# A change to a kernel

A Trainium2 kernel in raw Bass. Each change is traced through the code before it is run; then its result is given, and at the end why.

## The inputs

From the reference program:

~~~python
kernel_name = 'mk_cond_seq_d4_seqx_r4_b946c6'
~~~

The reference program's inputs, by name, type and shape:

~~~text
x: float32 [4, 512, 256]
cond_1024: float32 [4, 256]
L0_cond_norm1_w: float32 [256]
L0_cond_film1_w: float32 [256, 512]
L0_cond_film1_b: float32 [512]
L0_cond_q_w: float32 [256, 256]
L0_cond_q_b: float32 [256]
L0_cond_k_w: float32 [256, 256]
L0_cond_k_b: float32 [256]
L0_cond_v_w: float32 [256, 256]
L0_cond_v_b: float32 [256]
L0_cond_proj_w: float32 [256, 256]
L0_cond_proj_b: float32 [256]
L0_cond_norm2_w: float32 [256]
L0_cond_film2_w: float32 [256, 512]
L0_cond_film2_b: float32 [512]
L0_cond_mlp_w1: float32 [256, 1024]
L0_cond_mlp_b1: float32 [1024]
L0_cond_mlp_w2: float32 [1024, 256]
L0_cond_mlp_b2: float32 [256]
L1_cond_mat_qkv_w: float32 [768, 256]
L1_cond_q_bias: float32 [256]
L1_cond_v_bias: float32 [256]
L1_cond_scale_mul: float32 [1, 16, 1, 1]
L1_cond_proj_w: float32 [256, 256]
L1_cond_proj_b: float32 [256]
L1_cond_ada_w: float32 [1536, 256]
L1_cond_ada_b: float32 [1536]
L1_cond_fc1_w: float32 [1024, 256]
L1_cond_fc1_b: float32 [1024]
L1_cond_fc2_w: float32 [256, 1024]
L1_cond_fc2_b: float32 [256]
L2_cond_Wqkv: float32 [256, 768]
L2_cond_bqkv: float32 [768]
L2_cond_Wproj: float32 [256, 256]
L2_cond_bproj: float32 [256]
L2_cond_W1: float32 [256, 1024]
L2_cond_b1: float32 [1024]
L2_cond_W2: float32 [1024, 256]
L2_cond_b2: float32 [256]
L2_cond_Wt: float32 [256, 1536]
L2_cond_bt: float32 [1536]
L2_cond_g1: float32 [256]
L2_cond_be1: float32 [256]
L2_cond_g2: float32 [256]
L2_cond_be2: float32 [256]
L3_cond_ln_g: float32 [256]
L3_cond_ln_b: float32 [256]
L3_cond_Wg: float32 [256, 256]
L3_cond_bg: float32 [256]
L3_cond_Wb: float32 [256, 256]
L3_cond_bb: float32 [256]
L3_cond_Wqkv: float32 [768, 256]
L3_cond_bqkv: float32 [768]
L3_cond_Wp: float32 [256, 256]
L3_cond_bp: float32 [256]
L3_cond_W1: float32 [1024, 256]
L3_cond_b1: float32 [1024]
L3_cond_W2: float32 [256, 1024]
L3_cond_b2: float32 [256]
~~~

## The kernel

This version passes the check below. Parts that the changes do not touch are left out, as marked.

~~~python
from contextlib import ExitStack
import concourse.bass as bass
from concourse import mybir
F32 = mybir.dt.float32
F32R = mybir.dt.float32r
ALU = mybir.AluOpType
ACT = mybir.ActivationFunctionType
AX_X = mybir.AxisListType.X
LAYERS, BATCH, TOK, DIM, HID = 4, 4, 512, 256, 1024
HEADS, HD = 16, 16
P = 128
CH = DIM // P
TT = TOK // P
MT = HID // P
UNITS = HEADS // 4
JOBS = LAYERS * BATCH
TICKS = UNITS * TT
LEAD = 6
SHIFT_BACK = 4
RING = 7
PROBS = 12
BLK = 64
KS = BLK - 1
EPS = (1e-6, 1e-6, 1e-5, 1e-5)
SCALE = (DIM ** -0.5, 1.0, HD ** -0.5, 1.0)
C_Q, C_K, C_V, C_B1, C_MB, C_G, C_BE, N_COL = 0, 2, 4, 6, 14, 22, 26, 30
R_PB, R_FB, R_LB, POST_ROWS = 0, DIM, 2 * DIM, 3 * DIM
GATE_ROWS = 2 * DIM
LAYER_ROWS = POST_ROWS + GATE_ROWS
R_QK, R_SM, HEAD_ROWS = 0, 2 * DIM, 2 * DIM + HEADS
def layer(j):
    return j // BATCH
def batch(j):
    return j % BATCH
def multi(j):
    return layer(j) > 0
def bounded(j):
    return layer(j) == 1
def paired(kind, u):
    return layer(u // UNITS) == (1 if kind == "scores" else LAYERS - 1)
def direct(j):
    return layer(j) in (0, LAYERS - 1)
CODE = {"s": "scores", "m": "max", "a": "av", "t": "shift", "g": "gmax", "u": "shift1", "K": "stack", "C":
        "crow", "h": "hT1", "q": "q", "k": "k", "v": "v", "Q": "qktok", "Z": "qkss", "R": "qkroot", "I": "qkrs", "N":
        "qknorm", "o": "oT1", "O": "oT2", "p": "proj", "b": "stat1", "n": "norm1", "B": "stat2", "M": "norm2", "H":
        "hT2", "f": "fc1", "G": "gelu", "e": "fc2a", "d": "fc2", "r": "modrow", "c": "mod", "y": "gate", "Y": "gateout",
        "X": "gatecast", "F": "gatefix", "lm": "load_mod", "lg": "load_gate", "lr": "load_rows", "lq": "load_qkv", "lp":
        "load_wp", "lf": "load_w1", "ld": "load_w2", "wq": "split_qkv", "wp": "split_wp", "wf": "split_w1", "wd":
        "split_w2", "V": "vones", "i": "bias", "S": "scores0", "z": "soft0", "P": "pT0", "E": "headscale", "L": "fold",
        "T": "final", "W": "store", "A": "base", "D": "centre"}
def sequence(kind):
    jobs, ffn, many = range(JOBS), range(JOBS - BATCH), range(BATCH, JOBS)
    units, layers, gated = range(UNITS * BATCH, UNITS * JOBS), range(LAYERS), range(1, LAYERS)
    places = {"scores": (units, 16), "av": (units, TT), "stack": (units, 1), "shift": (units[UNITS * BATCH:], 2),
              "crow": (units[:UNITS * BATCH], 1), "load_gate": (gated, 1), "gate": (gated, 1), "gateout": (gated, 1),
              "gatecast": (many, 1), "oT1": (many, TT), "oT2": (many, CH), "hT2": (ffn, CH), "fc1": (ffn, MT),
              "gelu": (ffn, 2), "fc2a": (ffn, 2), "fc2": (ffn, 2), "norm2": (jobs[:-1], 1), "fold": (range(1), 2),
              "headscale": (range(1, 2), 1), "base": (jobs[-1:], 2), "centre": (jobs[-1:], TT), "load_rows": (layers, 1)}
    if kind == "max":
        return [(u, i if paired("max", u) else i ^ 1) for u in units[UNITS * BATCH:] for i in range(16)]
    if kind in ("load_mod", "modrow", "mod"):
        return [(l, i) for l in layers for i in range(mod_rows(l))]
    if kind in ("load_w1", "load_qkv"):
        first = (0, 2, 3, 1) if kind == "load_w1" else (0, 2, 1)
        return [(l, i) for l in layers for i in (sorted(first) if l else first)]
    if kind == "bias":
        return [(j, 0) for j in (0, 1, 2, 3, 12, 13, 15, 14)]
    if kind == "vones":
        return [(j, 0) for l in (1, LAYERS - 1) for j in (BATCH * l, BATCH * l + 1)]
    if kind in ("scores0", "soft0", "pT0"):
        return [(j, t) for j in range(BATCH) for t in range(TT)]
    if kind in ("qktok", "qkss", "qknorm"):
        return [(j, t) for j in many[:BATCH] for t in range(TT)]
    if kind in ("qkroot", "qkrs", "gmax", "shift1"):
        return [(j, i) for j in many[:BATCH] for i in range({"gmax": 16, "shift1": 2}.get(kind, 1))]
    if kind in ("final", "store", "gatefix"):
        return [(j, i) for j in jobs[-BATCH:] for i in range(1 if kind == "gatefix" else TT)]
    if kind.startswith(("load", "split")) and kind not in places:
        return [(l, i) for l in layers for i in range({"qkv": 3, "wp": 1}.get(kind.split("_")[1], 4))]
    there, n = places.get(kind, (jobs, 1 if kind in ("stat1", "norm1", "stat2") else 2))
    return [(a, i) for a in there for i in range(n)]
def mod_rows(l):
    return 2 if l < LAYERS - 1 else 1
TURNS = (
    "lf b wq lm n lq2 r c wq h2 b q2 wq L lm k2 v lq lp lf n lf v",
    "S2 ld z2 h2 lf S2 wp wf L z2 P r P3 lr i k c q wf2 wd p i p B lm k lm q wf b M r v",
    "S2 z H2 S2 c v P ld z ld n wd f3 G z ld f h r z wd P h P2 E wd e2 q k f2 G f2 p k q p B lq3 lp b M",
    "S4 z d z H v H d v z2 G n f4 h i P4 h e2 b n q k f G c f3 wq K2 q k p",
    "S4 C p i z B z3 wq v2 K h d P3 h V d wq P Q2 Z Q Z Q Z M Z R I C N4 p2 H2 v B v q k K lg q k f3 g C2 g f G g5 "
    "b g3 lf e2 g5 wp g M n G f lf f2 u2 f h2 H V",
    "s3 d2 s6 Q Z Q K s5 a2 Z s6 K Q Z H Q Z R I a2 N s4 v N3 v y q k C lm s4 a q k s5 a2 s g2 s2 g a s g5 f4 G a "
    "wf s3 g s b g e g2 s4 e s g s g s wf g K a s2 g C s3 a2 u n s3 u G f4 a ld a ld s6 wd d h2 d s C s",
    "s2 wd a2 s6 Q o Z Q s4 o3 Z Q O Z Q wf O a Z s R s p2 s6 a3 s4 I N2 s a B s6 N2 a M a q k q H Y k v H v g2 s4 "
    "a g2 b s4 f wf g s G g f3 wd g lr g3 a2 g6 e s6 wd e s6 a2 n s2 u2 f4 G r s6 lf d h d h s4 a4",
    "s6 X Q o3 c o Z s4 a2 s6 K Q2 Z O s2 Z s2 Q lf O C Z ld a R a ld s3 I s p X p v N2 s N s5 a2 B s4 N K a2 M s4 "
    "v q K k q H2 r k a s3 g2 f2 wq G g4 C f2 g3 s g2 a s2 e K g s g s3 a g s3 a g s4 wq b g e f4 C G C a u s5 n wq "
    "u d lq s4",
    "s2 a3 s6 lm o a K s4 o3 h C K2 d O2 h lq2 a2 s4 C s2 p2 s6 a k s6 B a2 s4 M q c q H k H b a2 lg s5 G s f4 v2 a "
    "m5 s e s m2 s K s2 a s m s m a s5 C2 s e s2 m s m2 K X a m4 s2 C G f4 m6 a2 n lp K2 s2 t2 d s m s2 m2 a X s",
    "s K2 m2 s m a s m2 s3 o4 s m2 s d s m s m3 h2 a t m2 t s m a s3 m3 q O2 k s4 p2 m6 a2 m s3 v B m s4 m y s2 m2 "
    "s2 a M s2 t2 q H s m3 k H s m3 a2 m s3 m K s a s3 m3 K f4 G m2 Y m2 a2 s m s m wp t2 e s2 b m s3 X e s m s2 wf "
    "m2 a s3 m3 f2 G f2 lf2 m2 a m2 s3 m a v t2 m s K s2 a m K X s3 n m2 a s2",
    "s m3 d s m3 wf m2 d a s m2 s2 m h o2 h o2 lr a ld2 t2 s m2 s2 m O2 q k wd s3 m s m a p m3 s3 lf p m s m s2 m a "
    "s m2 wd m B s3 q a s2 m2 s2 a t s3 M m2 t wf k H a m3 K2 s3 v H m2 lf m s v s m s2 m2 a s2 m2 s m a s2 m s lm "
    "b m2 G f4 t wf m4 t a2 s6 e s ld2 s m4 a2 n wd m s m s3 e s m s m3 f4 t G wd t K m4 a2 s6 d m4 s2 d",
    "s2 m3 s K a2 s3 m3 r o h o2 h o s m2 s a m2 s2 t2 a m2 s2 m2 O q O s3 m k p m s3 m2 p s2 m4 a2 m2 s B s3 q k s "
    "t2 lg s2 m a X s m s4 K2 a M m5 H v H c m s3 m a s2 m2 a s3 m3 v m3 s2 m f4 t2 G m3 s a2 s5 m b e s2 m3 s e m3 "
    "s3 a2 m3 lq m s2 f n f3 m2 G m2 t K t a s2 a m5 s wq K d s5",
    "s d s m2 s3 lq a m s3 m2 a m s m3 s h o4 wq h a2 t2 s2 m2 lq m2 O2 q k p m3 s3 p wq s2 m s m2 a s2 m s m2 V B "
    "a s4 m s q k M s4 t X a2 t s2 m4 H v H m2 s m s2 a s m2 s a m3 K s3 v s2 m4 f4 m4 G K t2 a2 s5 m b s e m4 s2 "
    "a2 s4 m2 n e m4 s m f4 t2 G m3 s a m s m2 s2 a m2 s4 d h2 m4 K2 d s",
    "s3 m2 a2 m s m s4 o4 m s m t2 a2 s3 m3 V q O2 k m s3 p s2 m4 q p s m2 s3 a m s m s2 m a s3 B m2 s v a t2 s M s "
    "m3 K2 s k H y H m Y m s2 a m s3 m2 a s3 m2 s a G m6 f4 v m3 s m2 e b s4 t2 a2 s3 m3 e s2 m2 s2 n a s2 m2 s m a "
    "m5 s f4 t m4 t a2 m2 G m s3 K d s5",
    "s K d lp s lr X s m4 a s m s m a s m s4 o3 h o h m2 t2 a2 s2 wp m4 O q O i s2 m2 k s2 F m s a s m5 p2 s2 m2 s "
    "m a m s4 m a t2 s B s a m3 s M s2 q K2 T k T s3 m a m2 s3 m2 X a s b s m3 s2 v2 m s2 T m a t n t K s m s W s2 "
    "m2 W2 a m s m2 s4 m a m2 s3 m2 a s2 m2 h m3 s a t2 m s2 T m2 s2 a m s3 m2 a",
    "s m2 s2 m a s m F s m s m a m s3 i m s o3 K s3 m2 a s2 W t2 m2 h o m4 a m2 q O2 m3 k p2 s m2 s3 a B s3 m3 q k "
    "t s3 m t a m2 s2 m M s v s2 m2 s2 a m s m s2 m a m s2 m s m2 a s m2 s m a s K m K s2 m2 t a t i m2 s2 T3 m s m "
    "a s2 m4 v m W3 X s2 m s m2 s m a m s3 m K m a i s t2 m s m s2 m2 s2 m2 a T m2 s3 m2 a",
    "s2 m3 a s m2 s3 o3 W o F s2 m t2 a s2 m4 s O2 a s3 m4 s p m2 s m s2 K p m s m s m s a s t s2 t a s B s2 m4 a "
    "s4 M a m2 s3 m2 T2 a s m2 T s2 m2 s m2 s X s a s2 t2 W3 s3 a s3 a s5 a s2 a s6 a F T s3 a2 A a o A W o3 W O2 "
    "p2 B D2 W2 D2 T2 W T2",
    )
def plan_steps():
    turn = {kind: iter(sequence(kind)) for kind in CODE.values()}
    plan = []
    for token in " ".join(TURNS).split():
        code = token.rstrip("0123456789")
        for _ in range(int(token[len(code):] or 1)):
            plan.append((CODE[code], *next(turn[CODE[code]])))
    return plan
PLAN = plan_steps()
RINGED = ("hT1", "v", "qktok", "q", "k", "max", "shift", "gmax", "shift1", "oT1", "oT2", "proj", "hT2", "fc1",
          "fc2a", "fc2", "gate", "modrow", "mod", "pT0", "fold", "scores", "scores0")
NTH, USE, USES = {}, {}, []
_count = {}
for _s in PLAN:
    _count[_s[0]] = _count.get(_s[0], 0) + 1
    NTH[_s] = _count[_s[0]]
    if _s[0] in RINGED:
        USE[_s] = len(USES)
        USES.append(_s)
TMP_BEFORE, _last = {}, {}
for _s in PLAN:
    if _s[0] in ("proj", "fc2a", "fc2"):
        if _s[0] == "proj" and direct(_s[1]):
            continue
# ... lines 149 to 151 left out
PIECES = [s for s in PLAN if s[0].startswith("split")]
EARLY = [("split_qkv", 0, i) for i in range(3)] + [("split_wp", 0, 0)] + [("hT1", 0, i) for i in range(CH)]
WARM, WARM_Q = 12, 5
READ_BEFORE, _read, _other = {}, {}, False
for _s in PLAN:
    if _s[0] in ("gelu", "qktok") and _s[2] == 0:
        READ_BEFORE[_s] = _read.get("fc2" if _s[0] == "qktok" else "q")
        assert _read.get("open", _s[0]) == _s[0], _s
        _read["open"] = _s[0]
    if _s[0] == "fc2":
        _read["fc2"] = _s
    if _s[0] in ("q", "k") and layer(_s[1]) == 1 or _s == ("modrow", 0, 1):
        _read["q"] = _s
    if _s[0] == "fc2" and _s[2] == 1 or _s[0] in ("q", "k") and _s[2] == 1 and layer(_s[1]) == 1 and _other:
        _read.pop("open", None)
    if _s[2] == 1 and _s[0] in ("q", "k"):
        _other = not _other
POST_READ, _reader = {}, None
for _s in PLAN:
    if _s[0] in ("hT2", "oT2") and _s[2] == 0:
        POST_READ[_s] = _reader
    if _s[0] == "fc1" or _s[0] == "proj" and multi(_s[1]):
        _reader = _s
def nth(kind, a, i=0):
    return NTH[(kind, a, i)]
def use(kind, a, i=0):
    return USE[(kind, a, i)] + 1
def cond_blocks_kernel(nc, x, cond, cols, rows, wqkv, wp, w1, w2, wmod, wgate, out):
    x_v = x.rearrange("b (t p) d -> p b t d", p=P)
    out_v = out.rearrange("b (t p) d -> p b t d", p=P)
    with ExitStack() as ctx:
        def sb(name, shape, dt=F32):
            return ctx.enter_context(nc.sbuf_tensor(name, shape, dt))
        def over(name, shape):
            return nc.alloc_sbuf_tensor_at(name, shape, F32, offset=nc.sbuf_base - 4 * shape[1] * shape[2])
        def rounded(name, shape, back):
            return nc.alloc_sbuf_tensor_at(name, shape, F32R, offset=nc.sbuf_base - back)
        def sem(name):
            return ctx.enter_context(nc.semaphore(name))
        X = sb("X", [P, BATCH * TT, DIM])
        unit = sb("unit", [P, P], F32R)
        ident = unit[:, :].bitcast(F32)
# ... lines 194 to 218 left out
        tok1 = over("tok1", [P, TT, DIM])
        tok2 = sb("tok2", [P, TT, DIM])
        hT_h = sb("hT_h", [P, CH, TOK], F32R)
        hT_l = sb("hT_l", [P, CH, TOK], F32R)
        hT_f = over("hT_f", [P, CH, TOK])
        postT_h = sb("postT_h", [P, CH, TOK], F32R)
        postT_l = sb("postT_l", [P, CH, TOK], F32R)
        postT_f = over("postT_f", [P, CH, TOK])
        sq = sb("sq", [P, TOK])
        mrow = sq[0:BATCH, :]
        condE = sq[:, 0:CH * BATCH].rearrange("p (c b) -> p c b", c=CH)
        qh = sb("qh", [P, 2, TOK], F32R)
        ql = sb("ql", [P, 2, TOK], F32R)
        kh = sb("kh", [P, 2, TOK], F32R)
        kl = sb("kl", [P, 2, TOK], F32R)
        SQ = [sb(f"SQ{i}", [P, 2, TOK], F32R) for i in range(4)]
        SK = [sb(f"SK{i}", [P, 2, TOK], F32R) for i in range(4)]
        VW = HEADS * (HD + 1)
        V, folded_h = [], []
# ... lines 238 to 261 left out
        def folded_v(b):
            return folded_h[b % 2][:, :, 0:DIM], (folded_l1 if b % 2 else folded_l0)[:, :, :]
        nm0, nb0, sum0, rc0 = [small[:, n, :] for small in [sb("small", [P, 4, TT])] for n in range(4)]
        grow = nc.dram_tensor("gate_rows", (LAYERS - 1, BATCH, GATE_ROWS), F32, kind="Internal").ap()
        AVB = ctx.enter_context(nc.psum_tensor("AVB", [P, TOK], F32))
        rings = ctx.enter_context(nc.psum_tensor("rings", [P, RING * TOK], F32))
        ring = [rings[:, TOK * i:TOK * i + TOK] for i in range(RING)]
        def double(kind, a, i):
            first = USE[(kind, a, i - i % 2)]
            return paired(kind, a) and USE[(kind, a, i - i % 2 + 1)] == first + 1 and first % RING < RING - 1
        def two_banks(kind, a, i):
            first = USE[(kind, a, i)] % RING
            return rings[:, TOK * first:TOK * first + 2 * TOK].rearrange("p (n k) -> p n k", n=2)
        def bank(kind, a, i=0):
            return ring[USE[(kind, a, i)] % RING]
        kinds = sorted({s[0] for s in PLAN if not s[0].startswith("load") and s[0] not in ("stack", "crow", "store", "gelu", "gateout", "gatecast", "gatefix", "fold")})
        done = {k: sem("done_" + k) for k in kinds}
        pe_ring = sem("pe_ring")
# ... lines 280 to 315 left out
        def STACK_IN(u):
            return 16 * 6 * ((u - UNITS * BATCH) // 4 + 1)
        def GATE_IN(j):
            return 16 * ((j - BATCH) // 2 + 1)
        def SHIFT_IN(u):
            return 16 * 2 * ((u - UNITS * BATCH) // 4 + 1)
        def slot_free(eng, u):
            if u - 4 >= UNITS * BATCH:
                eng.wait_ge(pe_ring, use("scores", u - 4, 4 * TT - 1))
        def unit_job(u):
            return u // UNITS
        def wcond(l):
            return condS if l in (1, 2) else condT
        parts_of = {"split_qkv": (wqkv_h, wqkv_l), "split_wp": (wp_h, wp_l), "split_w1": (w1_h, w1_l)}
        def part(which, kind, i):
            w = w2_h if kind == "split_w2" else parts_of[kind][0]
            if which:
                w = w2_l if kind == "split_w2" else parts_of[kind][1]
            return w[:, 2 * i:2 * i + 2, :] if kind == "split_w2" else w[:, :, DIM * i:DIM * (i + 1)]
        def piece(kind, a, i):
            n = PIECES.index((kind, a, i))
            if n < len(first_in):
                where = gT_f[:, n, :] if n < MT // 2 else probs[:, n, :]
                return where.rearrange("p (c n) -> p c n", c=CH)
            return raw[:, :, :]
        block = ctx.enter_context(nc.Block())
        @block.sync
        def _(sp):
# ... lines 344 to 347 left out
            for kind, a, i in PLAN:
                if (kind, a, i) == ("load_mod", 0, 0):
                    continue
                if kind in ("load_qkv", "load_wp", "load_w1", "load_w2"):
# ... lines 352 to 359 left out
                    got = raw_in if n >= len(first_in) else first_in[n]
                    sp.dma_start(piece(*step), src.rearrange("(c p) n -> p c n", p=P)).then_inc(got, 16)
                    if (kind, a, i) == ("load_qkv", 0, 2):
                        sp.dma_start(X[:, TT:2 * TT, :], x_v[:, 1]).then_inc(x_in[1], 16)
                    if (kind, a, i) == ("load_w1", 0, 3):
                        for b in range(2, BATCH):
                            sp.dma_start(X[:, b * TT:(b + 1) * TT, :], x_v[:, b]).then_inc(x_in[b], 16)
                        sp.dma_start(rowh[:, :], rows[LAYERS * LAYER_ROWS:].partition_broadcast(P)).then_inc(rows_in, 16)
                elif kind == "load_rows":
                    if a > 0:
                        sp.wait_ge(y2, nth("fc2", a * BATCH - 1, 1))
                    r = a * LAYER_ROWS
                    sp.dma_start(rowp[:, :], rows[r:r + POST_ROWS].partition_broadcast(P)).then_inc(in_rowp, 16)
                elif kind == "load_mod":
                    if a > 0 and i == 0:
                        sp.wait_ge(pe_ring, use("modrow", a - 1, mod_rows(a - 1) - 1 if a > 1 else 0))
                    elif a > 0:
                        sp.wait_ge(pe_ring, use("modrow", a, 0))
                    if (a, i) == (2, 0):
                        sp.wait_ge(pe_ring, use("gate", 1))
                    elif a == 3:
                        sp.wait_ge(pe_ring, use("gate", 2))
                    dst = qk[:, 0:2, :] if (a, i) == (0, 1) else wmod_s
                    src = wmod[a, :, 2 * DIM * i:2 * DIM * (i + 1)]
                    sp.dma_start(dst[:, :, :], src.rearrange("(c p) n -> p c n", p=P)).then_inc(in_mod[i], 16)
                elif kind == "load_gate":
                    sp.wait_ge(pe_ring, use("modrow", a, mod_rows(a) - 1))
                    if a > 1:
                        sp.wait_ge(grow_out, 16 * (a - 1))
                    sp.dma_start(wmod_s[:, :, :], wgate[a - 1].rearrange("(c p) n -> p c n", p=P)).then_inc(in_gate, 16)
                    r = a * LAYER_ROWS + POST_ROWS
                    sp.dma_start(rowg[:, :], rows[r:r + GATE_ROWS].partition_broadcast(BATCH)).then_inc(in_rowg, 16)
                elif kind == "gateout":
                    sp.wait_ge(done["gate"], nth("gate", a))
                    sp.dma_start(grow[a - 1], rowg[:, :]).then_inc(grow_out, 16)
                elif kind == "gatecast":
                    sp.wait_ge(grow_out, 16 * layer(a))
                    if a - 2 >= BATCH and layer(a - 2) < LAYERS - 1:
                        sp.wait_ge(done["fc2"], nth("fc2", a - 2, 1))
                    elif a - 2 >= BATCH:
                        sp.wait_ge(done["final"], nth("final", a - 2, TT - 1))
# ... lines 401 to 404 left out
                elif kind == "stack":
# ... lines 406 to 410 left out
                    for stack, parts in ((SQ[a % 4], (qh, ql, qh)), (SK[a % 4], (kh, kh, kl))):
                        for r, part in enumerate(parts):
                            src = part[2 * HD * g:2 * HD * g + 2 * HD, :, :]
                            sp.dma_start(stack[r:P:4, :, :].bitcast(F32), src.bitcast(F32)).then_inc(stacked[a % 4], 16)
                elif kind == "crow":
                    sp.wait_ge(done["shift1"], nth("shift1", unit_job(a), 1))
# ... lines 417 to 438 left out
        def _(pe):
# ... lines 440 to 452 left out
            def product(out, stationary, moving, first, last):
                (sh, sl), (mh, ml) = stationary, moving
                pe.matmul(out, sh, mh, start=first, stop=False)
                pe.matmul(out, sh, ml, start=False, stop=False)
                return pe.matmul(out, sl, mh, start=False, stop=last)
# ... lines 458 to 461 left out
            for kind, a, i in PLAN:
                o = claim(kind, a, i) if kind in RINGED else None
                mm = None
                if (kind, a, i) == ("q", 0, 0):
                    for _ in range(WARM_Q):
                        pe.matmul(o[:, :], SK[0][:, 0, 0:P], SK[0][:, 0, :], start=True, stop=True)
                if kind in ("q", "k", "qktok", "v"):
                    pe.wait_ge(done["hT1"], nth("hT1", a, 0))
                    part = {"q": 0, "k": 1, "qktok": 1, "v": 2}[kind]
                    pe.wait_ge(done["split_qkv"], nth("split_qkv", layer(a), part))
                if kind == "modrow":
                    pe.wait_ge(in_mod[i], 16 * (a + 1))
                    pe.wait_ge(cond_ready, 1)
                    src = qk[:, 0:2, :] if (a, i) == (0, 1) else wmod_s
                    for c in range(CH):
                        mm = pe.matmul(o[0:BATCH, :], wcond(a)[:, c, :], src[:, c, :],
                                       start=(c == 0), stop=(c == CH - 1))
                elif kind == "mod":
                    pe.wait_ge(done["modrow"], nth("modrow", a, i))
                    for m in range(4):
                        mm = pe.transpose(o[:, BATCH * m:BATCH * (m + 1)], mrow[:, m * P:(m + 1) * P],
                                          ident[0:BATCH, 0:BATCH])
                elif kind == "gate":
                    pe.wait_ge(in_gate, 16 * a)
                    pe.wait_ge(cond_ready, 1)
                    for c in range(CH):
                        mm = pe.matmul(o[0:BATCH, :], wcond(a)[:, c, :], wmod_s[:, c, :],
                                       start=(c == 0), stop=(c == CH - 1))
                elif kind in ("hT1", "hT2"):
                    src = tok1 if kind == "hT1" else tok2
                    norm = "norm1" if kind == "hT1" else "norm2"
                    pe.wait_ge(done[norm], nth(norm, a))
# ... lines 494 to 550 left out
                elif kind == "av":
# ... lines 552 to 557 left out
                    for n in range(4):
                        pe.wait_ge(done["scores"], 4 * t + n + 1)
                        h = 4 * g + n
                        mm = pe.matmul(AVB[32 * n:32 * n + 32, :], V[j % 2][:, i, (HD + 1) * h:(HD + 1) * h + 32],
                                       probs[:, (4 * t + n) % PROBS, :],
                                       start=(i == 0), stop=(i == TT - 1))
                    mm.then_inc(pe_av, 1)
                    continue
                elif kind == "scores0":
# ... lines 567 to 588 left out
                elif kind == "proj" and not multi(a):
                    pe.wait_ge(done["pT0"], nth("pT0", a, TT - 1))
                    pe.wait_ge(done["v"], nth("v", a, 1))
                    for t in range(2):
# ... lines 593 to 600 left out
                elif kind == "oT2":
                    if a == JOBS - 1:
                        for t in range(2):
                            pe.wait_ge(done["oT1"], nth("oT1", a, 2 * i + t))
                            for c in range(CH):
                                mm = pe.transpose(o[:, DIM * c + t * P:DIM * c + (t + 1) * P],
                                                  tok2[:, 2 * i + t, c * P:(c + 1) * P], ident[:, :])
                        mm.then_inc(pe_ring, 1)
                        continue
                    pe.wait_ge(done["oT1"], nth("oT1", a, TT - 1))
# ... lines 611 to 623 left out
                elif kind == "fc1":
                    pe.wait_ge(done["split_w1"], nth("split_w1", layer(a), i // 2))
                    for c in range(CH):
                        pe.wait_ge(done["hT2"], nth("hT2", a, c))
                        mm = product(o[:, :], [w[:, c, i * P:(i + 1) * P] for w in (w1_h, w1_l)],
                                     [h[:, c, :] for h in (postT_h, postT_l)], c == 0, c == CH - 1)
                elif kind in ("fc2a", "fc2"):
                    h = int(kind == "fc2")
                    for t in range(2):
                        tok = (2 * i + t) * P
                        for m in range(MT // 2):
                            if i == 0 and t == 0:
                                pe.wait_ge(g_lo, (nth("gelu", a, h) - 1) * (MT // 2) + m + 1)
                                pe.wait_ge(done["split_w2"], nth("split_w2", layer(a), 2 * h + m // 2))
                            mm = product(o[:, t * DIM:(t + 1) * DIM], [x[:, m, tok:tok + P] for x in (gT_h, gT_l)],
                                         [w[:, h * MT // 2 + m, :] for w in (w2_h, w2_l)], m == 0, m == MT // 2 - 1)
                if mm is not None:
                    mm.then_inc(pe_ring, 1)
        @block.scalar
        def _(act):
# ... lines 644 to 646 left out
            for kind, a, i in PLAN:
                if kind.startswith("split") and (kind, a, i) not in EARLY:
# ... lines 649 to 651 left out
                    if a > 0:
                        last = {"split_qkv": [("q", a * BATCH - 1, 1), ("k", a * BATCH - 1, 1), ("v", a * BATCH - 1, 1)][i % 3]
                                if a != 2 or i == 2 else ("qktok", a * BATCH - 1, TT - 1), "split_wp": ("proj", a * BATCH - 1, 1),
                                "split_w1": ("fc1", a * BATCH - 1, 2 * i + 1),
                                "split_w2": ("fc2a" if i < 2 else "fc2", a * BATCH - 1, 1)}[kind]
                        act.wait_ge(pe_ring, use(*last))
                    act.activation(part(0, kind, i), piece(kind, a, i), ACT.Copy).then_inc(w_hi, 1)
                elif kind == "headscale":
                    act.wait_ge(clip_ready, 1)
                    act.activation(smrow[:, :], smrow[:, :], ACT.Exp)
                    act.activation(raised, raised, ACT.Exp).then_inc(done[kind], 1)
                elif kind == "modrow":
                    act.wait_ge(pe_ring, use(kind, a, i))
                    if i > 0 or a > 0:
                        act.wait_ge(pe_ring, use("mod", a, 0) if i > 0 else use("mod", a - 1, mod_rows(a - 1) - 1))
                    act.activation(mrow[:, :], bank(kind, a, i)[0:BATCH, :], ACT.Copy
                                   ).then_inc(done[kind], 1)
                elif kind in ("hT1", "hT2"):
                    l, b, second = layer(a), batch(a), kind == "hT2"
                    act.wait_ge(pe_ring, use(kind, a, i))
                    act.wait_ge(done["mod"], nth("mod", l, min(int(second), mod_rows(l) - 1)))
                    n = 2 * second + i
                    if not second and a > 0 and i == 0:
                        act.wait_ge(pe_ring, use("v", a - 1, 1))
                    if second and i == 0 and POST_READ[(kind, a, i)]:
                        act.wait_ge(pe_ring, use(*POST_READ[(kind, a, i)]))
# ... lines 678 to 683 left out
                elif kind == "v":
# ... lines 685 to 691 left out
                    if multi(a):
                        if layer(a) in (1, LAYERS - 1) and batch(a) < 2 and i == 0:
                            act.wait_ge(done["vones"], nth("vones", a))
                        for t in range(2):
                            dst = V[a % 2][:, 2 * i + t, 0:VW].rearrange("p (h e) -> p h e", e=HD + 1)[:, :, 0:HD]
                            ins = act.activation(dst, src[:, t * DIM:(t + 1) * DIM].rearrange("p (h d) -> p h d", d=HD),
                                                 ACT.Copy)
                        ins.then_inc(done["v"], 1)
                    else:
                        act.activation(folded_v(a)[0][:, 2 * i:2 * i + 2, :],
                                       src[:, :].rearrange("p (t d) -> p t d", t=2), ACT.Copy).then_inc(hi_v0, 1)
                elif kind == "qkss":
                    t = nth(kind, a, i) - 1
                    act.wait_ge(done["qktok"], t + 1)
                    if t >= 1:
                        act.wait_ge(done["qkss"], t)
                    if (a, i) == (2 * BATCH - 1, 0):
                        act.wait_ge(pe_ring, use("mod", 2, 0))
                    act.activation(sq[:, :], qk[:, i, :], ACT.Square).then_inc(sq_ready, 1)
                elif kind == "qkroot":
                    act.wait_ge(ss_ready, nth(kind, a))
                    act.activation(rs[:, :, :], ss[:, :, :], ACT.Sqrt).then_inc(done[kind], 1)
                elif kind in ("q", "k"):
                    l = layer(a)
                    act.wait_ge(pe_ring, use(kind, a, i))
                    col = (C_Q if kind == "q" else C_K) + i
                    if a > BATCH:
                        for g in range(UNITS):
                            act.wait_ge(stacked[g], STACK_IN(UNITS * (a - 1) + g))
                    elif a > 0:
                        act.wait_ge(pe_ring, use("scores0", a - 1, TT - 1))
                    hi = qh if kind == "q" else kh
                    if l == 1:
                        act.activation(hi[:, i, :], bank(kind, a, i)[:, :], ACT.Copy).then_inc(hi_qk[kind], 1)
                    else:
                        act.activation(hi[:, i, :], bank(kind, a, i)[:, :], ACT.Identity,
                                       bias=colv[:, l, col:col + 1]).then_inc(hi_qk[kind], 1)
                elif kind == "scores" and not (double(kind, a, i) and i % 2):
# ... lines 730 to 733 left out
                    elif n == 0:
                        act.wait_ge(pe_ring, use("pT0", BATCH - 1, TT - 1))
                    elif n == 4:
                        act.wait_ge(pe_ring, use("proj", BATCH - 1, 1))
                    if two:
                        act.activation(probs[:, n % PROBS:n % PROBS + 2, :], two_banks(kind, a, i), ACT.Exp,
                                       scale=SCALE[layer(unit_job(a))]).then_inc(done["scores"], 2)
                    else:
                        act.activation(probs[:, n % PROBS, :], bank(kind, a, i)[:, :], ACT.Exp,
                                       scale=SCALE[layer(unit_job(a))]).then_inc(done["scores"], 1)
                elif kind == "scores0":
                    t = nth("scores0", a, i) - 1
                    act.wait_ge(nb_ready, t + 1)
                    if t >= TT:
                        act.wait_ge(pe_ring, use("pT0", a - 1, i))
                        act.wait_ge(done["soft0"], nth("soft0", a - 1, i))
                    act.activation(probs[:, i, :], bank(kind, a, i)[:, :], ACT.Exp, bias=nb0[:, i:i + 1],
                                   scale=SCALE[0], accum_out=sum0[:, i:i + 1]).then_inc(exp0, 1)
                elif kind == "pT0":
# ... lines 753 to 755 left out
                    act.activation(pT_h[:, :, i * P:(i + 1) * P],
                                   bank(kind, a, i)[:, :].rearrange("p (k q) -> p k q", k=TT),
                                   ACT.Copy).then_inc(hi_in[kind], 1)
                elif kind == "av" and i == TT - 1:
                    act.wait_ge(pe_av, nth("av", a, i))
# ... lines 761 to 763 left out
                    if g == 0 and j == BATCH:
                        act.wait_ge(pe_ring, use("proj", j - 1, 1))
                    act.activation(oU[:, g, :], AVB[:, :], ACT.Copy).then_inc(unit_out, 1)
                elif kind == "oT2":
                    l = layer(a)
# ... lines 769 to 783 left out
                elif kind == "gelu":
                    for m in range(i * MT // 2, (i + 1) * MT // 2):
                        act.wait_ge(pe_ring, use("fc1", a, m))
                        if m == 0 and READ_BEFORE[(kind, a, i)]:
                            act.wait_ge(pe_ring, use(*READ_BEFORE[(kind, a, i)]))
                        if m == MT // 2:
                            act.wait_ge(pe_ring, use("fc2a", a, 1))
                        elif m == 0 and a > 0:
                            act.wait_ge(pe_ring, use("fc2", a - 1, 1))
                        elif m == 0:
                            act.wait_ge(done["split_w1"], nth("split_w1", 0, 3))
                            act.wait_ge(done["split_wp"], 1)
                        col = C_B1 + m
                        for dst in (gT_f, gT_h):
                            ins = act.activation(dst[:, m % (MT // 2), :], bank("fc1", a, m)[:, :], ACT.Gelu,
                                                 bias=colv[:, layer(a), col:col + 1])
                        ins.then_inc(done["fc1"], 1)
        @block.vector
        def _(dve):
            n_seq = [0]
            def link(ins):
                n_seq[0] += 1
                ins.then_inc(dve_seq, 1)
                dve.wait_ge(dve_seq, n_seq[0])
# ... lines 808 to 821 left out
            for kind, a, i in PLAN:
# ... lines 823 to 834 left out
                elif kind == "mod":
                    l, q, n = a, a % 2, 2 * i
                    dve.wait_ge(pe_ring, use(kind, a, i))
                    if l >= 2:
                        dve.wait_ge(done["hT2"], nth("hT2", (l - 1) * BATCH - 1, CH - 1))
                    if nth(kind, a, i) > 1:
                        dve.wait_ge(done["mod"], nth(kind, a, i) - 1)
                    mb = colv[:, l, C_MB + 4 * i:C_MB + 4 * i + 4].unsqueeze(2).to_broadcast([P, 4, BATCH])
                    link(nc.vector.tensor_tensor(modr[:, :, :], bank(kind, a, i)[:, 0:4 * BATCH].rearrange(
# ... lines 844 to 850 left out
                    link(nc.vector.tensor_tensor(sc, sc, be, ALU.mult))
                    nc.vector.tensor_tensor(modb[:, q, n:n + 2, :], sc, sh, ALU.add).then_inc(done["mod"], 1)
                elif (kind, a, i) in EARLY and kind == "hT1":
                    dve.wait_ge(hi_in[kind], nth(kind, a, i))
                    nc.vector.tensor_tensor(hT_l[:, i, :], hT_f[:, i, :], hT_h[:, i, :].bitcast(F32), ALU.subtract
                                            ).then_inc(done[kind], 1)
                elif kind == "split_wp" and a == 0:
                    dve.wait_ge(pe_ring, use("fold", 0, 1))
                    dve.wait_ge(in_rowp, 16)
                    nc.vector.tensor_tensor(rowp[:, R_PB:R_PB + DIM], bank("fold", 0, 1)[:, 0:DIM], rowp[:, R_PB:R_PB + DIM],
                                            ALU.add).then_inc(done[kind], 1)
                elif (kind, a, i) == ("split_qkv", 0, 2):
                    dve.wait_ge(pe_ring, use("fold", 0, 0))
                    folded = bank("fold", 0, 0)[:, :].rearrange("p (c d) -> p c d", c=CH)
                    link(nc.vector.tensor_copy(part(0, kind, i), folded))
# ... lines 866 to 880 left out
                elif kind == "gate":
                    dve.wait_ge(pe_ring, use(kind, a))
                    dve.wait_ge(in_rowg, 16 * a)
                    nc.vector.tensor_tensor(rowg[:, :], bank(kind, a)[0:BATCH, :], rowg[:, :], ALU.add
                                            ).then_inc(done["gate"], 1)
                elif kind in ("stat1", "stat2") and not (kind == "stat2" and a == JOBS - 1):
                    w = int(kind == "stat2")
# ... lines 888 to 892 left out
                    else:
                        dve.wait_ge(done["fc2"], nth("fc2", a - BATCH, 1))
                    if nth(kind, a) > 1:
                        dve.wait_ge(rstd2 if w else rstd1, nth(kind, a) - 1)
# ... lines 897 to 930 left out
                elif kind == "norm2":
# ... lines 932 to 935 left out
                    elif a > 0:
                        dve.wait_ge(pe_ring, use("hT2", a - 1, CH - 1))
                    for t in range(TT):
                        if l == 0:
# ... lines 940 to 1073 left out
                elif kind == "oT1":
                    dve.wait_ge(pe_ring, use(kind, a, i))
                    if i == 0 and layer(a - 1) < LAYERS - 1:
                        dve.wait_ge(pe_ring, use("hT2", a - 1, CH - 1))
                    elif i == 0:
                        dve.wait_ge(out_sem, 16 * nth("final", a - 1, TT - 1))
# ... lines 1080 to 1107 left out
                elif kind in ("proj", "fc2a", "fc2"):
# ... lines 1109 to 1116 left out
                    if kind == "fc2":
                        dve.wait_ge(done["fc2a"], nth("fc2a", a, i))
                        nc.vector.tensor_tensor(dst, src, dst, ALU.add).then_inc(y2, 1)
                    else:
                        nc.vector.tensor_tensor(dst, src, rowp[:, off:off + DIM].unsqueeze(1).to_broadcast([P, 2, DIM]),
                                                ALU.add).then_inc(y1 if kind == "proj" else done["fc2a"], 1)
        @block.gpsimd
        def _(pool):
            n_seq = [0]
            def link(ins):
                n_seq[0] += 1
                ins.then_inc(pool_seq, 1)
                pool.wait_ge(pool_seq, n_seq[0])
# ... lines 1130 to 1135 left out
            for kind, a, i in PLAN:
# ... lines 1137 to 1145 left out
                elif kind == "gelu":
                    for m in range(MT // 2):
                        pool.wait_ge(done["fc1"], nth("fc1", a, i * MT // 2 + m))
                        nc.gpsimd.tensor_tensor(gT_l[:, m, :], gT_f[:, m, :], gT_h[:, m, :].bitcast(F32), ALU.subtract
                                                ).then_inc(g_lo, 1)
# ... lines 1151 to 1185 left out
                elif kind == "gatefix":
# ... lines 1187 to 1193 left out
                    nc.gpsimd.tensor_tensor(gm, gm, rowp[:, R_FB:R_FB + DIM], ALU.mult)
                    nc.gpsimd.tensor_tensor(bt, bt, sq[:, 0:DIM], ALU.add).then_inc(gates_ready, 1)
                elif kind == "bias":
                    pool.wait_ge(done["norm1"], nth("norm1", a))
# ... lines 1198 to 1221 left out
LOG_RAISE = -0.328504066972036
def kernel(**inputs):
# ... lines 1224 to 1228 left out
    def regroup(w):
        return w.reshape(HEADS, HD, 3, -1).transpose(2, 0, 1, 3).reshape(3 * DIM, -1)
    def parts(w, order):
        return np.concatenate([w[..., DIM * n:DIM * (n + 1)] for n in order], axis=-1)
    def by_unit(w, blocks):
        out = [w[..., DIM * n:DIM * (n + 1)] for n in range(w.shape[-1] // DIM)]
        for n in range(blocks):
            v = out[n].reshape(-1, UNITS, 2, 2, HD).transpose(0, 2, 1, 3, 4)
            out[n] = v.reshape(w.shape[:-1] + (DIM,))
        return np.concatenate(out, axis=-1)
# ... lines 1239 to 1241 left out
    wp = np.stack([g["L0_cond_proj_w"], g["L1_cond_proj_w"].T, g["L2_cond_Wproj"], g["L3_cond_Wp"].T])
# ... lines 1243 to 1256 left out
    bqkv = [np.concatenate([g["L0_cond_q_b"], g["L0_cond_k_b"], g["L0_cond_v_b"]]),
            np.concatenate([np.tile(np.repeat(g["L1_cond_scale_mul"].reshape(UNITS, 2, 2).transpose(0, 2, 1), TT), 4),
# ... lines 1259 to 1276 left out
    for name, a in host.items():
        a = np.ascontiguousarray(a)
        arrays[f"in_{name}"] = a
        args.append(nc.dram_tensor(f"in_{name}", a.shape, mybir.dt.from_np(a.dtype), kind="ExternalInput").ap())
    out = nc.dram_tensor("out", (BATCH, TOK, DIM), F32, kind="ExternalOutput").ap()
# ... lines 1282 to 1285 left out
~~~

## The check

Each version is built for the chip and then run in the instruction-level simulator with its race detector on. The run must end, and the outputs must be finite and agree with the reference within bounds. A version can fail by a data race, a semaphore race, a deadlock, NaN or inf, wrong values, a read of memory that it has not written, or a refusal by the build. The simulator fills memory that was never written with NaN and refuses most reads of bytes that still belong to an earlier tile. The race detector takes semaphore waits and drains, with what follows from them, as order. Queue order serves between TensorE's matmuls and transposes, except in the row-tile case below; on another engine it does not order a compute instruction's write after an earlier compute instruction's read, whatever the distance. It also counts as data races, when nothing orders them, two engines on one PSUM bank and 32-partition quadrant, reads included; two matmuls from different row tiles of one tiling mode into one bank and quadrant; and two Pool instructions in which different Q7 cores both read or both write the same 16 partitions, the cores being counted from each operand's start partition. A wait on an engine's compute instruction covers its earlier compute instructions. Most reads of SBUF or PSUM bytes last written under another tensor's name are refused, padding included.

## Change 1, to the kernel above

~~~diff
--- before.py
+++ after.py
@@ -43,7 +43,7 @@
 CODE = {"s": "scores", "m": "max", "a": "av", "t": "shift", "g": "gmax", "u": "shift1", "K": "stack", "C":
         "crow", "h": "hT1", "q": "q", "k": "k", "v": "v", "Q": "qktok", "Z": "qkss", "R": "qkroot", "I": "qkrs", "N":
         "qknorm", "o": "oT1", "O": "oT2", "p": "proj", "b": "stat1", "n": "norm1", "B": "stat2", "M": "norm2", "H":
-        "hT2", "f": "fc1", "G": "gelu", "e": "fc2a", "d": "fc2", "r": "modrow", "c": "mod", "y": "gate", "Y": "gateout",
+        "hT2", "f": "fc1", "G": "gelu", "e": "fc2a", "d": "fc2", "c": "mod", "y": "gate", "Y": "gateout",
         "X": "gatecast", "F": "gatefix", "lm": "load_mod", "lg": "load_gate", "lr": "load_rows", "lq": "load_qkv", "lp":
         "load_wp", "lf": "load_w1", "ld": "load_w2", "wq": "split_qkv", "wp": "split_wp", "wf": "split_w1", "wd":
         "split_w2", "V": "vones", "i": "bias", "S": "scores0", "z": "soft0", "P": "pT0", "E": "headscale", "L": "fold",
@@ -58,7 +58,7 @@
               "headscale": (range(1, 2), 1), "base": (jobs[-1:], 2), "centre": (jobs[-1:], TT), "load_rows": (layers, 1)}
     if kind == "max":
         return [(u, i if paired("max", u) else i ^ 1) for u in units[UNITS * BATCH:] for i in range(16)]
-    if kind in ("load_mod", "modrow", "mod"):
+    if kind in ("load_mod", "mod"):
         return [(l, i) for l in layers for i in range(mod_rows(l))]
     if kind in ("load_w1", "load_qkv"):
         first = (0, 2, 3, 1) if kind == "load_w1" else (0, 2, 1)
@@ -82,20 +82,20 @@
 def mod_rows(l):
     return 2 if l < LAYERS - 1 else 1
 TURNS = (
-    "lf b wq lm n lq2 r c wq h2 b q2 wq L lm k2 v lq lp lf n lf v",
-    "S2 ld z2 h2 lf S2 wp wf L z2 P r P3 lr i k c q wf2 wd p i p B lm k lm q wf b M r v",
-    "S2 z H2 S2 c v P ld z ld n wd f3 G z ld f h r z wd P h P2 E wd e2 q k f2 G f2 p k q p B lq3 lp b M",
-    "S4 z d z H v H d v z2 G n f4 h i P4 h e2 b n q k f G c f3 wq K2 q k p",
+    "lf b wq lm n lq2 c wq h2 b q2 wq L lm k2 v lq lp lf n lf v",
+    "S2 ld z2 h2 lf S2 wp wf L z2 P c P3 lr i k q wf2 wd p i p B lm k lm q wf b M c v",
+    "S2 z H2 S2 v P ld z ld n wd f3 G z ld f h c z wd P h P2 E wd e2 q k f2 G f2 p k q p B lq3 lp b M",
+    "S4 z d z H v H d v z2 G n f4 h i P4 h e2 b n q k f G f3 wq K2 q k p",
     "S4 C p i z B z3 wq v2 K h d P3 h V d wq P Q2 Z Q Z Q Z M Z R I C N4 p2 H2 v B v q k K lg q k f3 g C2 g f G g5 "
     "b g3 lf e2 g5 wp g M n G f lf f2 u2 f h2 H V",
     "s3 d2 s6 Q Z Q K s5 a2 Z s6 K Q Z H Q Z R I a2 N s4 v N3 v y q k C lm s4 a q k s5 a2 s g2 s2 g a s g5 f4 G a "
     "wf s3 g s b g e g2 s4 e s g s g s wf g K a s2 g C s3 a2 u n s3 u G f4 a ld a ld s6 wd d h2 d s C s",
     "s2 wd a2 s6 Q o Z Q s4 o3 Z Q O Z Q wf O a Z s R s p2 s6 a3 s4 I N2 s a B s6 N2 a M a q k q H Y k v H v g2 s4 "
-    "a g2 b s4 f wf g s G g f3 wd g lr g3 a2 g6 e s6 wd e s6 a2 n s2 u2 f4 G r s6 lf d h d h s4 a4",
-    "s6 X Q o3 c o Z s4 a2 s6 K Q2 Z O s2 Z s2 Q lf O C Z ld a R a ld s3 I s p X p v N2 s N s5 a2 B s4 N K a2 M s4 "
-    "v q K k q H2 r k a s3 g2 f2 wq G g4 C f2 g3 s g2 a s2 e K g s g s3 a g s3 a g s4 wq b g e f4 C G C a u s5 n wq "
+    "a g2 b s4 f wf g s G g f3 wd g lr g3 a2 g6 e s6 wd e s6 a2 n s2 u2 f4 G c s6 lf d h d h s4 a4",
+    "s6 X Q o3 o Z s4 a2 s6 K Q2 Z O s2 Z s2 Q lf O C Z ld a R a ld s3 I s p X p v N2 s N s5 a2 B s4 N K a2 M s4 "
+    "v q K k q H2 c k a s3 g2 f2 wq G g4 C f2 g3 s g2 a s2 e K g s g s3 a g s3 a g s4 wq b g e f4 C G C a u s5 n wq "
     "u d lq s4",
-    "s2 a3 s6 lm o a K s4 o3 h C K2 d O2 h lq2 a2 s4 C s2 p2 s6 a k s6 B a2 s4 M q c q H k H b a2 lg s5 G s f4 v2 a "
+    "s2 a3 s6 lm o a K s4 o3 h C K2 d O2 h lq2 a2 s4 C s2 p2 s6 a k s6 B a2 s4 M q q H k H b a2 lg s5 G s f4 v2 a "
     "m5 s e s m2 s K s2 a s m s m a s5 C2 s e s2 m s m2 K X a m4 s2 C G f4 m6 a2 n lp K2 s2 t2 d s m s2 m2 a X s",
     "s K2 m2 s m a s m2 s3 o4 s m2 s d s m s m3 h2 a t m2 t s m a s3 m3 q O2 k s4 p2 m6 a2 m s3 v B m s4 m y s2 m2 "
     "s2 a M s2 t2 q H s m3 k H s m3 a2 m s3 m K s a s3 m3 K f4 G m2 Y m2 a2 s m s m wp t2 e s2 b m s3 X e s m s2 wf "
@@ -103,8 +103,8 @@
     "s m3 d s m3 wf m2 d a s m2 s2 m h o2 h o2 lr a ld2 t2 s m2 s2 m O2 q k wd s3 m s m a p m3 s3 lf p m s m s2 m a "
     "s m2 wd m B s3 q a s2 m2 s2 a t s3 M m2 t wf k H a m3 K2 s3 v H m2 lf m s v s m s2 m2 a s2 m2 s m a s2 m s lm "
     "b m2 G f4 t wf m4 t a2 s6 e s ld2 s m4 a2 n wd m s m s3 e s m s m3 f4 t G wd t K m4 a2 s6 d m4 s2 d",
-    "s2 m3 s K a2 s3 m3 r o h o2 h o s m2 s a m2 s2 t2 a m2 s2 m2 O q O s3 m k p m s3 m2 p s2 m4 a2 m2 s B s3 q k s "
-    "t2 lg s2 m a X s m s4 K2 a M m5 H v H c m s3 m a s2 m2 a s3 m3 v m3 s2 m f4 t2 G m3 s a2 s5 m b e s2 m3 s e m3 "
+    "s2 m3 s K a2 s3 m3 c o h o2 h o s m2 s a m2 s2 t2 a m2 s2 m2 O q O s3 m k p m s3 m2 p s2 m4 a2 m2 s B s3 q k s "
+    "t2 lg s2 m a X s m s4 K2 a M m5 H v H m s3 m a s2 m2 a s3 m3 v m3 s2 m f4 t2 G m3 s a2 s5 m b e s2 m3 s e m3 "
     "s3 a2 m3 lq m s2 f n f3 m2 G m2 t K t a s2 a m5 s wq K d s5",
     "s d s m2 s3 lq a m s3 m2 a m s m3 s h o4 wq h a2 t2 s2 m2 lq m2 O2 q k p m3 s3 p wq s2 m s m2 a s2 m s m2 V B "
     "a s4 m s q k M s4 t X a2 t s2 m4 H v H m2 s m s2 a s m2 s a m3 K s3 v s2 m4 f4 m4 G K t2 a2 s5 m b s e m4 s2 "
@@ -132,7 +132,7 @@
     return plan
 PLAN = plan_steps()
 RINGED = ("hT1", "v", "qktok", "q", "k", "max", "shift", "gmax", "shift1", "oT1", "oT2", "proj", "hT2", "fc1",
-          "fc2a", "fc2", "gate", "modrow", "mod", "pT0", "fold", "scores", "scores0")
+          "fc2a", "fc2", "gate", "mod", "pT0", "fold", "scores", "scores0")
 NTH, USE, USES = {}, {}, []
 _count = {}
 for _s in PLAN:
@@ -160,7 +160,7 @@
         _read["open"] = _s[0]
     if _s[0] == "fc2":
         _read["fc2"] = _s
-    if _s[0] in ("q", "k") and layer(_s[1]) == 1 or _s == ("modrow", 0, 1):
+    if _s[0] in ("q", "k") and layer(_s[1]) == 1 or _s == ("mod", 0, 1):
         _read["q"] = _s
     if _s[0] == "fc2" and _s[2] == 1 or _s[0] in ("q", "k") and _s[2] == 1 and layer(_s[1]) == 1 and _other:
         _read.pop("open", None)
@@ -225,7 +225,6 @@
         postT_l = sb("postT_l", [P, CH, TOK], F32R)
         postT_f = over("postT_f", [P, CH, TOK])
         sq = sb("sq", [P, TOK])
-        mrow = sq[0:BATCH, :]
         condE = sq[:, 0:CH * BATCH].rearrange("p (c b) -> p c b", c=CH)
         qh = sb("qh", [P, 2, TOK], F32R)
         ql = sb("ql", [P, 2, TOK], F32R)
@@ -372,9 +371,9 @@
                     sp.dma_start(rowp[:, :], rows[r:r + POST_ROWS].partition_broadcast(P)).then_inc(in_rowp, 16)
                 elif kind == "load_mod":
                     if a > 0 and i == 0:
-                        sp.wait_ge(pe_ring, use("modrow", a - 1, mod_rows(a - 1) - 1 if a > 1 else 0))
+                        sp.wait_ge(pe_ring, use("mod", a - 1, mod_rows(a - 1) - 1 if a > 1 else 0))
                     elif a > 0:
-                        sp.wait_ge(pe_ring, use("modrow", a, 0))
+                        sp.wait_ge(pe_ring, use("mod", a, 0))
                     if (a, i) == (2, 0):
                         sp.wait_ge(pe_ring, use("gate", 1))
                     elif a == 3:
@@ -383,7 +382,7 @@
                     src = wmod[a, :, 2 * DIM * i:2 * DIM * (i + 1)]
                     sp.dma_start(dst[:, :, :], src.rearrange("(c p) n -> p c n", p=P)).then_inc(in_mod[i], 16)
                 elif kind == "load_gate":
-                    sp.wait_ge(pe_ring, use("modrow", a, mod_rows(a) - 1))
+                    sp.wait_ge(pe_ring, use("mod", a, mod_rows(a) - 1))
                     if a > 1:
                         sp.wait_ge(grow_out, 16 * (a - 1))
                     sp.dma_start(wmod_s[:, :, :], wgate[a - 1].rearrange("(c p) n -> p c n", p=P)).then_inc(in_gate, 16)
@@ -469,18 +468,14 @@
                     pe.wait_ge(done["hT1"], nth("hT1", a, 0))
                     part = {"q": 0, "k": 1, "qktok": 1, "v": 2}[kind]
                     pe.wait_ge(done["split_qkv"], nth("split_qkv", layer(a), part))
-                if kind == "modrow":
+                if kind == "mod":
                     pe.wait_ge(in_mod[i], 16 * (a + 1))
                     pe.wait_ge(cond_ready, 1)
                     src = qk[:, 0:2, :] if (a, i) == (0, 1) else wmod_s
-                    for c in range(CH):
-                        mm = pe.matmul(o[0:BATCH, :], wcond(a)[:, c, :], src[:, c, :],
-                                       start=(c == 0), stop=(c == CH - 1))
-                elif kind == "mod":
-                    pe.wait_ge(done["modrow"], nth("modrow", a, i))
                     for m in range(4):
-                        mm = pe.transpose(o[:, BATCH * m:BATCH * (m + 1)], mrow[:, m * P:(m + 1) * P],
-                                          ident[0:BATCH, 0:BATCH])
+                        for c in range(CH):
+                            mm = pe.matmul(o[:, BATCH * m:BATCH * (m + 1)], src[:, c, m * P:(m + 1) * P], wcond(a)[:, c, :],
+                                           start=(c == 0), stop=(c == CH - 1))
                 elif kind == "gate":
                     pe.wait_ge(in_gate, 16 * a)
                     pe.wait_ge(cond_ready, 1)
@@ -660,12 +655,6 @@
                     act.wait_ge(clip_ready, 1)
                     act.activation(smrow[:, :], smrow[:, :], ACT.Exp)
                     act.activation(raised, raised, ACT.Exp).then_inc(done[kind], 1)
-                elif kind == "modrow":
-                    act.wait_ge(pe_ring, use(kind, a, i))
-                    if i > 0 or a > 0:
-                        act.wait_ge(pe_ring, use("mod", a, 0) if i > 0 else use("mod", a - 1, mod_rows(a - 1) - 1))
-                    act.activation(mrow[:, :], bank(kind, a, i)[0:BATCH, :], ACT.Copy
-                                   ).then_inc(done[kind], 1)
                 elif kind in ("hT1", "hT2"):
                     l, b, second = layer(a), batch(a), kind == "hT2"
                     act.wait_ge(pe_ring, use(kind, a, i))
@@ -705,8 +694,6 @@
                     act.wait_ge(done["qktok"], t + 1)
                     if t >= 1:
                         act.wait_ge(done["qkss"], t)
-                    if (a, i) == (2 * BATCH - 1, 0):
-                        act.wait_ge(pe_ring, use("mod", 2, 0))
                     act.activation(sq[:, :], qk[:, i, :], ACT.Square).then_inc(sq_ready, 1)
                 elif kind == "qkroot":
                     act.wait_ge(ss_ready, nth(kind, a))
~~~

### Trace

1. Hunks in order.
- `CODE`: code "r" (`modrow`) goes.
- `sequence`: `modrow` leaves the (l, i) list.
- `TURNS`: each "r" becomes "c" and each old "c" is deleted.
- `RINGED`: `modrow` goes, so seven ring uses vanish and later banks shift.
- `_read["q"]`: set by ("mod", 0, 1).
- `mrow`, the alias of `sq[0:4]`, goes.
- SP: `load_mod` and `load_gate` wait on `use("mod", ...)`.
- PE: `mod` becomes 8 matmuls into `o[:, 4m:4m+4]`.
- ACT: the `modrow` copy goes with its waits; one wait in `qkss` goes.

2. Does the plan still supply each step once? New "c": turn 1 one, turn 2 two ("P c P3", "M c v"), turn 3 one ("h c z"), turn 7 one ("G c s6"), turn 8 one ("H2 c k"), turn 12 one ("m3 c o"). That is 7, and `mod_rows` gives 2+2+2+1 = 7. The steps are (0,0), (0,1), (1,0), (1,1), (2,0), (2,1), (3,0).

3. Shapes and values. Before: cond^T times wmod gave [4, 512], then four transposes gave [128, 4] at columns 4m. Now stationary `src[:, c, m*P:(m+1)*P]` is [128, 128], moving `wcond(a)[:, c, :]` is [128, 4], output is [128, 4] at columns 4m. Contraction runs over the same 128 rows and the two c. m=0 fills columns 0..3, m=3 fills 12..15; DVE reads `[:, 0:4 * BATCH]`. Same numbers, same layout.

4. Operand legality. Both operands were already matmul operands, with the roles swapped. `src` is filled by a plain SP DMA from an F32 DRAM tensor, and the neighbouring stack DMA bitcasts its F32R tiles to F32. The declarations are left out, but the dtype pair is the same as before. The output is full 128 partitions and 64 bytes wide, inside one bank.

5. Four accumulation groups share one bank: does a later `start` spoil an earlier one? The Trainium skill's PSUM page says `first_mm` clears bits, not data, over the whole bank. The loop has m outside and c inside, so group m's c=1 matmul completes before group m+1's start. Only closed groups lose bits, and their data stays. With c=1 the bits of that group's columns have just been set by c=0, so it adds.

6. `wmod_s` overwritten too soon? Its reader is now `mod` itself. `load_mod(1,0)` waits `use("mod", 0, 0)`, since (0,1) reads `qk`. `load_mod(1,1)` waits mod(1,0); `load_gate(1)` waits mod(1,1); `load_mod(2,0)` waits mod(1,1) and gate 1; `load_mod(3,0)` waits mod(2,1) and gate 2. `pe_ring` is incremented on the last matmul, and matmuls complete in program order. Every overwrite follows the last read.

7. `qk` is read by mod(0,1). The first `gelu` (turn 3, "f3 G") comes after "P c P3" in turn 2, so `READ_BEFORE` holds ("mod", 0, 1), and ACT waits `use(*READ_BEFORE[...])`. Same guard, new name.

8. Waits removed with ACT `modrow`: `pe_ring` for the row, and for the previous transpose's read of `mrow`. Both protected only the row bank and `mrow`. PE also loses `done["modrow"]`. Does something lean on it? `modb` is overwritten by DVE for l >= 2 after `done["hT2"]` of job 4(l-1)-1: job 3 for l=2, job 7 for l=3. That wait is kept, and ACT's earlier `hT1` reads precede it. `modr` reuse keeps the `done["mod"]` wait.

9. The `qkss` wait: mod(2,0) read `mrow`, which was inside `sq`, before Square for (7,0) overwrote it. No mod touches `sq` now. Does the first write of `sq` by ACT still follow the use of `condE`? PE's mod(0,0) waits `cond_ready`, and later PE results reach ACT through `pe_ring` long before turn 5. The `condE` writer and reader are in lines left out; that chain remains through mod(0,0).

10. DVE now meets `mod` at the old row position: can it block something PE needs? mod(0,0): `in_mod[0]` is loaded at the start, and `hT1` follows it in the plan. mod(0,1): `in_mod[1]` at 16 comes from "L lm" in turn 1. mod(1,0) needs 32 from `load_mod(1,0)` ("B lm"), which waits only mod(0,0). mod(1,1): `load_mod(1,1)` waits mod(1,0), which does not wait for it.

11. mod(2,1) stands in turn 8 ("H2 c k") while its load "lm" is in turn 9. Is this a cycle? SP runs the plan ahead and stops only at its waits. Between the two points SP has crows, stacks and `lq`. K numbers 9 to 11 are job 6, whose q and k lie in turn 7; crows 9 to 11 need `shift1` of job 6, the "u2" of turn 7. PE already waited `in_mod[1]` at 48 at exactly this place under `modrow`. What is new is DVE waiting there; its next ring work (`k`, gmax) depends on PE steps behind the same point, so it loses nothing SP could use. The remaining SP waits are partly in left-out lines.

12. mod(2,0) in turn 7 needs hT2 of (3,1): H counts are job 0 in turn 3, job 1 in turn 4, job 2 in turn 5, and (3,0) then (3,1) in turns 5 and 6. It is earlier. mod(3,0) in turn 12 needs job 7, whose H steps are in turn 10. It is earlier as well, and its load "lm" is in turn 11.

13. Ring shift. Removing uses makes the use seven back lie at the same place or earlier in the plan. `claim` is left out; every surviving use indexes `USE`. `double` tests `first % RING < RING - 1`, so other pairs now go together. No removed letter stood between two "s" of one pair, so adjacency is unchanged. With "s a s", `av` waits for 4t+n+1 scores up to the multiple 4t+4, never half of the pending pair, so ACT waiting for the second score forms no cycle.

14. Left-out code that looks up `modrow` in `USE`, `NTH` or `done` would raise a build error, but none is printed. `kinds` derives from `PLAN`, so `done["modrow"]` disappears cleanly in the shown lines.

15. Weighing: no fault emerges. The riskiest new access is PE's read of `wmod_s` as stationary against the next DMA, closed by `sp.wait_ge(pe_ring, use("mod", ...))`; next is the moved DVE `mod`, closed by step 11. The forecast is a pass, with residual doubt over `claim` and the new bank pairing.

Verdict before the run: it passes the check (chance of passing: 84 in 100).

### Result

The version passed the check.

## Why change 1 passed

A near version deadlocked:

~~~text
DeadlockException: Deadlock detected!
simulate(): machine quiescent with 9 timeline(s) still parked — deadlock:
  Core 0: PE waits for SP, SP waits for PE.
  Core 0: PE is stuck at I-4828 (Matmult, kernel.py:544): shifted1 (Sem165) is 96 and must be >= 128. SP I-330 (DMACopy, kernel.py:420) would add 16, but comes 11 instructions after I-316, where SP is stuck; 17 more instructions would add to it.
  Core 0: SP is stuck at I-316 (EventSemaphore, just before kernel.py:388): pe_ring (Sem141) is 516 and must be >= 539. PE I-4828 (Matmult, kernel.py:544) would add 1, but PE is stuck at it; 1359 more instructions would add to it.
[cut]
~~~

From that version to this one (the hunks that bear on the fault; 2 others are left out):

~~~diff
--- before.py
+++ after.py
@@ -92,9 +92,9 @@
     "wf s3 g s b g e g2 s4 e s g s g s wf g K a s2 g C s3 a2 u n s3 u G f4 a ld a ld s6 wd d h2 d s C s",
     "s2 wd a2 s6 Q o Z Q s4 o3 Z Q O Z Q wf O a Z s R s p2 s6 a3 s4 I N2 s a B s6 N2 a M a q k q H Y k v H v g2 s4 "
-    "a g2 b s4 f wf g s G g f3 wd g lr g3 a2 g6 e s6 wd e s6 a2 n s2 u2 f4 G s6 lf d h d h s4 a4",
-    "s6 X Q o3 c o Z s4 a2 s6 K Q2 Z O s2 Z s2 Q lf O C Z ld a R a ld s3 I s p X p v N2 s N s5 a2 B s4 N K a2 M s4 "
-    "v q K k q H2 k a s3 g2 f2 wq G g4 C f2 g3 s g2 a s2 e K g s g s3 a g s3 a g s4 wq b g e f4 C G C a u s5 n wq "
+    "a g2 b s4 f wf g s G g f3 wd g lr g3 a2 g6 e s6 wd e s6 a2 n s2 u2 f4 G c s6 lf d h d h s4 a4",
+    "s6 X Q o3 o Z s4 a2 s6 K Q2 Z O s2 Z s2 Q lf O C Z ld a R a ld s3 I s p X p v N2 s N s5 a2 B s4 N K a2 M s4 "
+    "v q K k q H2 c k a s3 g2 f2 wq G g4 C f2 g3 s g2 a s2 e K g s g s3 a g s3 a g s4 wq b g e f4 C G C a u s5 n wq "
     "u d lq s4",
-    "s2 a3 s6 lm o a K s4 o3 h C K2 d O2 h lq2 a2 s4 C s2 p2 s6 a k s6 B a2 s4 M q c q H k H b a2 lg s5 G s f4 v2 a "
+    "s2 a3 s6 lm o a K s4 o3 h C K2 d O2 h lq2 a2 s4 C s2 p2 s6 a k s6 B a2 s4 M q q H k H b a2 lg s5 G s f4 v2 a "
     "m5 s e s m2 s K s2 a s m s m a s5 C2 s e s2 m s m2 K X a m4 s2 C G f4 m6 a2 n lp K2 s2 t2 d s m s2 m2 a X s",
     "s K2 m2 s m a s m2 s3 o4 s m2 s d s m s m3 h2 a t m2 t s m a s3 m3 q O2 k s4 p2 m6 a2 m s3 v B m s4 m y s2 m2 "
~~~

The riskiest place is SP's in-order queue. `load_gate` (2), the `lg` of turn 9, holds SP until `use("mod", a, mod_rows(a) - 1)`, that is mod(2,1). Behind it stand `C2` and a further `C`, the crows of units 29, 30 and 31. By the letters, scores of unit 29 begin at `s2 p2` in turn 9, before `lg`. So SP must run ahead of PE, and mod(2,1) must come before that point.

This version puts mod(2,1) at modrow's old place, `H2 c k` in turn 8, so SP's wait is met well before PE needs those crows.

The near version kept it at `M q c q` in turn 9, later than those scores. PE stopped at a Matmult needing `shifted1` 128 (it held 96). SP stopped just before the `load_gate` DMA with `pe_ring` 516 of 539, 23 increments short, and the missing DMA came 11 instructions behind. That the wanted crow is unit 29's is likely: the lines using `shifted1` are left out.

The deciding rule comes from code and message: each queue stops at its wait, so an increment placed behind that wait must not be needed for it. The passing kernel was protected because `load_gate` waited on modrow, which stood at turn 8.

On a chip. No chip run of this version is shown, and a pass in the simulator leaves that open.

The trace in hindsight. The forecast was right. Step 11 came nearest: it placed mod(2,1) at `H2 c k`, noted that modrow stood there, and asked about a cycle with SP. It followed `load_mod`, however, and not `load_gate`; step 6 treated that wait only as protection of `wmod_s`. The run-ahead of SP to the crows behind `lg` was not traced, so the real risk was closed only in part. Step 13 rests on the left-out `claim` and on the left-out definition of `t` in `av`; step 11 leaves some SP waits open, and steps 4 and 9 rest on unprinted declarations and writers. The simulator's pass settles these doubts for this check only.

To carry over. When a step that a DMA queue waits on is replaced by a later step, check that the new step still precedes all PE work needing DMAs queued behind that wait.
